# A change to a kernel

A Trainium2 kernel in raw Bass. Each change is traced through the code before it is run; then its result is given, and at the end why.

## The inputs

From the reference program:

~~~python
kernel_name = 'mk_flamingo_gated_d4_seqx_r4_48f84c'
~~~

The reference program's inputs, by name, type and shape:

~~~text
x: float32 [8, 256, 512]
fside_S2_0: float32 [256]
ctx_2048: float32 [8, 256, 512]
mask_SxS2_bc0: bool [256, 256]
mask_BxS2_bk0: bool [8, 256]
g_xattn: float32 [4]
g_ffn: float32 [4]
L0_xattn_k: float32 [32, 512]
L0_ffn_W_up: float32 [2048, 512]
L0_ffn_W_gate: float32 [2048, 512]
L0_ffn_W_down: float32 [512, 2048]
L1_xattn_w: float32 [512]
L1_xattn_u: float32 [512]
L1_ffn_weight: float32 [512, 512]
L1_ffn_scale_weight: float32 [512]
L1_ffn_bias: float32 [512]
L2_xattn_Wq: float32 [512, 512]
L2_xattn_bq: float32 [512]
L2_xattn_Wk: float32 [128, 512]
L2_xattn_bk: float32 [128]
L2_xattn_Wv: float32 [128, 512]
L2_xattn_bv: float32 [128]
L2_xattn_Wo: float32 [512, 512]
L2_xattn_bo: float32 [512]
L2_ffn_W_syn: float32 [2048, 512]
L2_ffn_b_syn: float32 [2048]
L2_ffn_W_out: float32 [512, 2048]
L2_ffn_b_out: float32 [512]
L2_ffn_gamma: float32 [512]
L2_ffn_beta: float32 [512]
L3_xattn_wq: float32 [512, 2048]
L3_xattn_wk: float32 [512, 512]
L3_xattn_wv: float32 [512, 512]
L3_xattn_wo: float32 [2048, 512]
L3_xattn_wk_ctx: float32 [512, 512]
L3_xattn_wv_ctx: float32 [512, 512]
L3_xattn_q_norm_w: float32 [128]
L3_xattn_k_norm_w: float32 [128]
L3_ffn_up_weight: float32 [2048, 512]
L3_ffn_down_weight: float32 [512, 2048]
L3_ffn_up_scale: float32 [2048]
L3_ffn_down_scale: float32 [512]
L3_ffn_output_scale: float32 [1]
~~~

## The kernel

This version passes the check below. Parts that the changes do not touch are left out, as marked.

~~~python
import math
from contextlib import ExitStack
import numpy as np
import concourse.bass as bass
from concourse import mybir
F32 = mybir.dt.float32
F16 = mybir.dt.float16
BF16 = mybir.dt.bfloat16
U8 = mybir.dt.uint8
U16 = mybir.dt.uint16
ALU = mybir.AluOpType
ACT = mybir.ActivationFunctionType
AX = mybir.AxisListType
P = 128
B, S, D = 8, 256, 512
TT = S // P
KD = D // P
E = 2048
KE = E // P
NTILES = B * TT
PAIRS = B // 2
HC, HW = 32, 8
CH = 1024
# ... lines 24 to 27 left out
class Chain:
    def __init__(self, eng, sem):
        self.eng, self.sem, self.total, self.at = eng, sem, 0, None
    def step(self, ins):
        self.total += 1
        ins.then_inc(self.sem, 1)
        return ins
    def settle(self):
        value = self.total if self.at is None else self.at + (self.total - self.start)
        self.eng.wait_ge(self.sem, value)
    def link(self, ins):
        self.step(ins)
        self.settle()
    def enter(self, i, per, trips, first=0):
        self.start, self.per, self.trips = self.total, per, trips
        self.at = i * per + (self.start - first * per)
    def leave(self):
        assert self.total - self.start == self.per, (self.total - self.start, self.per)
        self.total = self.start + self.per * self.trips
# ... lines 47 to 52 stand in the diff
        def sem(name):
            return ctx.enter_context(nc.semaphore(name))
        X = sb("x_stream", [P, NTILES, D])
        area_a = sb("area_a", [P, 12288])
        area_b = sb("area_b", [P, 12288])
        area_c = sb("area_c", [P, 8192])
        area_g = sb("area_g", [P, 5120])
        xn = sb("xn", [P, 2, TT, D])
        xTh = sb("xT_high", [P, 2, KD, S], F16)
        xTl = sb("xT_low", [P, 2, KD, S], F16)
        stage = sb("stage", [P, 2, CH])
        ident = sb("ident", [P, P])
        identb = sb("ident_bf", [P, P], BF16)
        ones = sb("ones", [P, P])
        stats = sb("stats", [P, TT, 6])
        mv = sb("mean_var", [P, TT, 2])
        rstd = sb("rstd", [P, TT])
        half_pow = sb("half_pow", [P, 16])
        eps_col = sb("eps_col", [P, TT])
# ... lines 72 to 77 stand in the diff
            v = area[:, byte // 4:(byte + n + 3) // 4]
            if dt != F32:
                v = v.bitcast(dt)
            if len(shape) == 2:
                v = v.rearrange("p (a b) -> p a b", a=shape[0])
            if len(shape) == 3:
                v = v.rearrange("p (a b c) -> p a b c", a=shape[0], b=shape[1])
            return v
        names = {}
        def S1(name):
            k = names.setdefault(name, len(names))
            return sc[:, k:k + 1]
        sems = {}
        def sig(name):
            if name not in sems:
                sems[name] = sem(name)
            return sems[name]
        def at(i, par, per, k):
            if i is None:
                return k
            return i * (2 * per) + (par * per + k)
        block = ctx.enter_context(nc.Block())
        vT = view(area_b, 0, [KD * B, S]).rearrange("p (k b) s -> p k b s", k=KD)
        cT = view(area_c, 0, [KD * B, S]).rearrange("p (k b) s -> p k b s", k=KD)
        kv = view(area_b, 32768, [2, KD, 512])
        ctx_nat = view(area_g, 0, [2, TT, D])
        toep = view(area_g, 8192, [2, 512])
        skip_prod = view(area_g, 12288, [TT, D])
        conv_tmp = view(area_g, 16384, [2, 512])
# ... lines 107 to 113 left out
        def front_norm(dve, chain, i, par, sub, xi, buf):
# ... lines 115 to 120 left out
            dve.wait_ge(sig("front_rstd"), fcount(i, par, sub, 1, 1))
            for t_ in range(TT):
                nc.vector.tensor_scalar(xn[:, buf, t_, :], X[:, xi * TT + t_, :], mv[:, t_, 0:1], rstd[:, t_:t_ + 1],
                                        ALU.subtract, ALU.mult).then_inc(sig("xn_ready"), 1)
        def front_rstd(pool, pchain, i, par, sub):
            pool.wait_ge(sig("front_stats"), fcount(i, par, sub, TT, TT))
            pchain.link(nc.gpsimd.tensor_tensor(rstd[:, :], mv[:, :, 1], eps_col[:, :], ALU.add))
            nc.gpsimd.tensor_tensor(rstd[:, :], rstd[:, :], half_pow[:, 0:TT], ALU.pow).then_inc(sig("front_rstd"), 1)
        def front_transpose(pe, i, par, sub, buf):
            for t_ in range(TT):
                pe.wait_ge(sig("xn_ready"), fcount(i, par, sub, TT, t_ + 1))
                pe.wait_ge(sig("front_bank_free"), fcount(i, par, sub, TT, t_ + 1))
# ... lines 133 to 135 left out
        def front_high(act, i, par, sub, buf):
            for t_ in range(TT):
                act.wait_ge(sig("xT_ready"), fcount(i, par, sub, TT, t_ + 1))
                nc.scalar.activation(xTh[:, buf, :, t_ * P:(t_ + 1) * P], psum[:, 0, :].rearrange("p (k n) -> p k n", k=KD),
                                     ACT.Copy, scale=LN_SCALE).then_inc(sig("xT_high_ready"), 1)
        def front_low(dve, i, par, sub, buf):
            for t_ in range(TT):
                dve.wait_ge(sig("xT_high_ready"), fcount(i, par, sub - 1, TT, t_ + 1))
                nc.vector.scalar_tensor_tensor(out=xTl[:, buf, :, t_ * P:(t_ + 1) * P],
                                               in0=psum[:, 0, :].rearrange("p (k n) -> p k n", k=KD), scalar=LN_SCALE,
                                               in1=xTh[:, buf, :, t_ * P:(t_ + 1) * P], op0=ALU.mult,
                                               op1=ALU.subtract).then_inc(sig("front_bank_free"), 1)
        def front_done(pe, i, par, sub):
            pe.wait_ge(sig("front_bank_free"), fcount(i, par, sub, TT, TT + 1))
# ... lines 150 to 154 left out
        def add_prep(sub, mats):
            steps = []
            m0 = len(names)
            for k, m in enumerate(mats):
                if m[2] != "sign":
                    for c in range(m[1]):
                        steps.append((len(plan) + len(steps), 1, k, c))
            n1 = len(steps)
            for k, m in enumerate(mats):
                for c in range(m[1]):
                    steps.append((len(plan) + len(steps), 2, k, c))
            plan.extend(steps)
            return mats, steps, n1
        def prep_load(sp, prep):
            mats, steps, n1 = prep
            for j, pas, k, c in steps:
# ... lines 171 to 176 stand in the diff
            scaled = False
            for j, pas, k, c in steps:
                kind = mats[k][2]
                if pas == 2 and kind == "ternary":
                    continue
                if pas == 2 and kind == "split" and not scaled:
                    act.wait_ge(sig("prep_scalars"), NORM_NO[sub])
                    scaled = True
                act.wait_ge(sig(f"stage_loaded{j % 2}"), 16 * (j // 2 + 1))
                if pas == 1:
                    nc.scalar.activation(stage[:, j % 2, :], stage[:, j % 2, :], ACT.Abs if kind == "ternary" else ACT.Square,
                                         accum_out=part[:, col:col + 1]).then_inc(sig("stage_free"), 1)
                    col += 1
                elif kind == "split":
                    nc.scalar.activation(mats[k][3][:, c * CH:(c + 1) * CH], stage[:, j % 2, :], ACT.Copy,
                                         scale=S1(f"s_{mats[k][0]}")).then_inc(sig("prep_high"), 1)
                else:
                    nc.scalar.activation(mats[k][3][:, c * CH:(c + 1) * CH], stage[:, j % 2, :], ACT.Sign).then_inc(sig("stage_free"), 1)
        def prep_dve(dve, chain, prep, sub, hi_count):
            mats, steps, n1 = prep
            if n1:
                dve.wait_ge(sig("stage_free"), steps[0][0] + n1)
                col = 0
                nm = 0
                for m in mats:
                    if m[2] != "sign":
                        chain.step(nc.vector.reduce_sum(sc[:, 80 + nm:81 + nm], part[:, col:col + m[1]], AX.X))
                        col += m[1]
                        nm += 1
                chain.settle()
                nc.vector.tensor_copy(part[:, 24:24 + nm], sc[:, 80:80 + nm]).then_inc(sig("prep_sums"), 1)
                dve.wait_ge(sig("prep_total"), PREP_NO[sub])
                chain.link(nc.vector.tensor_scalar(sc[:, 80:80 + nm], psum[:, 7, 0:nm], 1e-30, None, ALU.max))
                if mats[0][2] == "ternary":
                    for k, m in enumerate(mats):
                        n = P * CH * m[1]
                        chain.step(nc.vector.tensor_scalar(S1(f"mean_{m[0]}"), psum[:, 7, k:k + 1], 1.0 / n, None, ALU.mult))
                        chain.step(nc.vector.tensor_scalar(S1(f"up_{m[0]}"), psum[:, 7, k:k + 1], 0.5 / n, 0.5e-8, ALU.mult, ALU.add))
                        chain.step(nc.vector.tensor_scalar(S1(f"dn_{m[0]}"), psum[:, 7, k:k + 1], -0.5 / n, -0.5e-8, ALU.mult, ALU.add))
                    chain.settle()
                else:
                    nc.vector.tensor_copy(sc[:, 88:88 + nm], sc[:, 80:80 + nm]).then_inc(sig("prep_squares"), 1)
                    dve.wait_ge(sig("prep_roots"), NORM_NO[sub])
                    for k, m in enumerate(mats):
                        chain.step(nc.vector.tensor_scalar(S1(f"s_{m[0]}"), sc[:, 88 + k:89 + k], NORM, None, ALU.mult))
                        chain.step(nc.vector.scalar_tensor_tensor(out=S1(f"inv_{m[0]}"), in0=sc[:, 88 + k:89 + k], scalar=1.0 / NORM,
# ... lines 223 to 228 stand in the diff
                m = mats[k]
                if m[2] == "ternary":
                    dve.wait_ge(sig(f"stage_loaded{j % 2}"), 16 * (j // 2 + 1))
                    chain.link(nc.vector.tensor_scalar(prep_tmp[:, j % 2, :], stage[:, j % 2, :], S1(f"dn_{m[0]}"), None, ALU.is_lt))
                    nc.vector.scalar_tensor_tensor(out=m[3][:, c * CH:(c + 1) * CH], in0=stage[:, j % 2, :],
                                                   scalar=S1(f"up_{m[0]}"), in1=prep_tmp[:, j % 2, :], op0=ALU.is_gt,
                                                   op1=ALU.subtract).then_inc(sig("stage_free"), 1)
                else:
                    hi_count[0] += 1
                    dve.wait_ge(sig("prep_high"), hi_count[0])
                    nc.vector.scalar_tensor_tensor(out=m[4][:, c * CH:(c + 1) * CH], in0=stage[:, j % 2, :],
                                                   scalar=S1(f"s_{m[0]}"), in1=m[3][:, c * CH:(c + 1) * CH], op0=ALU.mult,
                                                   op1=ALU.subtract).then_inc(sig("stage_free"), 1)
        def prep_pe(pe, sub, nm):
            pe.wait_ge(sig("prep_sums"), PREP_NO[sub])
            nc.tensor.matmul(psum[:, 7, 0:nm], ones[:, :], part[:, 24:24 + nm], start=True, stop=True).then_inc(sig("prep_total"), 1)
        def prep_pool(pool, sub, nm):
            pool.wait_ge(sig("prep_squares"), NORM_NO[sub])
            nc.gpsimd.tensor_tensor(sc[:, 88:88 + nm], sc[:, 88:88 + nm], half_pow[:, 0:nm], ALU.pow).then_inc(sig("prep_roots"), 1)
        prep_tmp = view(area_g, 16384, [2, CH], F16)
        def flat(area, byte, n):
            return view(area, byte, [n], F16)
        prep1 = add_prep(1, [("w0_up", 8, "ternary", flat(area_a, 0, 8192), None),
                             ("w0_gate", 8, "ternary", flat(area_a, 16384, 8192), None),
                             ("w0_down", 8, "ternary", flat(area_a, 32768, 8192), None)])
        w0_up = view(area_a, 0, [KD, E], F16)
        w0_gate = view(area_a, 16384, [KD, E], F16)
        w0_down = view(area_a, 32768, [KE, D], F16)
        hTh = view(area_b, 0, [KE, S], F16)
        hTl = view(area_b, 8192, [KE, S], F16)
# ... lines 259 to 264 stand in the diff
                sp.sem_inc(sig(name), n)
            for dst, src in ((ident[:, :], "c_ident"), (block_mask, "c_block"), (skip_col, "skip"), (gates[:, :], "gates")):
                a = t[src]
                sp.dma_start(dst, a.partition_broadcast(P) if src == "gates" else a).then_inc(sig("constants_loaded"), 16)
        def sp_stage0(sp):
            xd = t["x"].rearrange("(n p) d -> p n d", p=P)
            for c in range(4):
                sp.dma_start(X[:, c * 4:(c + 1) * 4, :], xd[:, c * 4:(c + 1) * 4, :]).then_inc(sig("x_loaded"), 16)
            for k in range(KD):
                sp.dma_start(cT[:, k, :, :], t["ctxT"][:, k]).then_inc(sig("ctxT_loaded"), 16)
            cn = t["ctx"].rearrange("(b t p) d -> p b t d", p=P, t=TT)
            with sp.Fori(0, PAIRS) as i:
# ... lines 277 to 286 stand in the diff
                    pc.enter(i, 2, PAIRS) if par == 0 else None
                    front_rstd(pool, pc, i, par, 0)
                    pool.wait_ge(sig(f"ctx_nat_loaded{par}"), i * 16 + 16)
                    for t_ in range(TT):
                        pool.wait_ge(sig("xn_ready"), at(i, par, TT, t_ + 1))
# ... lines 292 to 294 left out
                pc.leave()
            pool.wait_ge(sig("front_bank_free"), 2 * B + 1)
            pool.wait_ge(sig("ctxT_loaded"), 16 * KD)
            with pool.Fori(0, HC // 2) as i:
                for par in range(2):
                    pool.wait_ge(sig("kv_used"), i * 2 + (par + 1))
                    for k in range(KD):
                        cols = bass.ds((i * 2 + par) * HW, HW)
                        nc.gpsimd.tensor_tensor(
                            kv[:, par, k, :].rearrange("p (b i j) -> p b i j", b=B, i=HW),
                            vT[:, k, :, cols].unsqueeze(3).broadcast_to([P, B, HW, HW]),
                            cT[:, k, :, cols].unsqueeze(2).broadcast_to([P, B, HW, HW]), ALU.mult).then_inc(sig("kv_ready"), 1)
        def dve_stage0(dve, dc):
# ... lines 308 to 311 left out
            dc.settle()
            nc.vector.memset(ones[:, :], 1.0).then_inc(sig("tables_ready"), 1)
            dve.wait_ge(sig("gates_ready"), 1)
            dve.wait_ge(sig("x_loaded"), 64)
            with dve.Fori(0, PAIRS) as i:
                dc.enter(i, 8, PAIRS)
                for par in range(2):
                    front_norm(dve, dc, i, par, 0, i * 2 + par, par)
                    for t_ in range(TT):
                        dve.wait_ge(sig("xT_ready"), at(i, par, TT, t_ + 1))
                        nc.vector.tensor_copy(vT[:, :, i * 2 + par, t_ * P:(t_ + 1) * P],
                                              psum[:, 0, :].rearrange("p (k n) -> p k n", k=KD)).then_inc(sig("front_bank_free"), 1)
                    for t_ in range(TT):
                        dve.wait_ge(sig("skip_ps_ready"), at(i, par, TT, t_ + 1 + TT))
                        dc.link(nc.vector.tensor_tensor(conv_tmp[:, t_, :], psum[:, 2 + t_, :], ctx_nat[:, par, t_, :], ALU.mult))
                        xt = X[:, (i * 2 + par) * TT + t_, :]
                        nc.vector.scalar_tensor_tensor(out=xt, in0=conv_tmp[:, t_, :], scalar=gates[:, 0:1], in1=xt,
# ... lines 329 to 352 stand in the diff
                                               op0=ALU.mult, op1=ALU.add).then_inc(sig("conv_added"), 1)
            dve.wait_ge(sig("conv_added"), NTILES)
        def pe_stage0(pe):
            pe.wait_ge(sig("tables_ready"), 1)
            with pe.Fori(0, PAIRS) as i:
                for par in range(2):
                    front_transpose(pe, i, par, 0, par)
                    for t_ in range(TT):
                        pe.wait_ge(sig("skip_prod_ready"), at(i, par, TT, t_ + 1))
                        pe.wait_ge(sig("skip_added"), at(i, par, TT, t_ + 1 + TT))
# ... lines 363 to 368 stand in the diff
                    for m in range(KD):
                        pe.wait_ge(sig("kv_ready"), at(i, par, KD, m + 1))
                        pe.wait_ge(sig("y_drained"), at(i, par, KD, m + 1))
                        for k in range(m + 1):
                            last = nc.tensor.matmul(psum[:, 4 * par + m, :], toep[:, par, (m - k) * P:(m - k + 1) * P],
                                                    kv[:, par, k, :], start=(k == 0), stop=(k == m))
                        last.then_inc(sig("y_ready"), 1)
                    pe.wait_ge(sig("y_ready"), at(i, par, KD, KD))
                    pe.sem_inc(sig("kv_used"), 1)
            pe.wait_ge(sig("conv_reduced"), HC)
            for n in range(NTILES):
                if n >= 4:
                    pe.wait_ge(sig("conv_added"), n - 3)
                for k in range(KD):
                    last = nc.tensor.transpose(psum[:, 2 + n % 4, k * P:(k + 1) * P],
                                               vT[:, k, n // TT, (n % TT) * P:(n % TT + 1) * P], ident[:, :])
                last.then_inc(sig("conv_T"), 1)
        def act_stage0(act):
            act.wait_ge(sig("constants_loaded"), 64)
            nc.scalar.activation(gates[:, :], gates[:, :], ACT.Tanh).then_inc(sig("gates_ready"), 1)
# ... lines 389 to 398 stand in the diff
            front_rstd(pool, pc, None, 0, 1)
            with pool.Fori(0, PAIRS) as i:
                pc.enter(i, 2, PAIRS)
                for par in range(2):
# ... lines 403 to 409 stand in the diff
                for t_ in range(TT):
                    if j == 0:
                        pe.wait_ge(sig("ffn0_added"), at(i, par, TT, t_ + 1))
                    if t_ == 0:
                        pe.wait_ge(sig("hid_low_ready"), at(i, par, NJ, j + 1))
                    for k in (2 * j, 2 * j + 1):
                        for n, h in enumerate((hTh, hTl)):
                            last = nc.tensor.matmul(psum[:, 6 + t_, :], h[:, k, t_ * P:(t_ + 1) * P], w0_down[:, k, :],
# ... lines 418 to 420 left out
            with pe.Fori(0, PAIRS) as i:
                for par in range(2):
                    front_done(pe, i, par, 1)
                    for j in range(NJ):
                        pe.wait_ge(sig("hid_ready"), at(i, par, NJ, j + 1))
                        for side, w in ((0, w0_up), (1, w0_gate)):
                            bank = 2 + 2 * (j % 2) + side
                            for m in (2 * j, 2 * j + 1):
                                out = psum[:, bank, (m % 2) * S:(m % 2 + 1) * S]
                                for k in range(KD):
                                    for n, xt in enumerate((xTh, xTl)):
                                        last = nc.tensor.matmul(out, w[:, k, m * P:(m + 1) * P], xt[:, par, k, :],
                                                                start=(k == 0 and n == 0), stop=(k == KD - 1 and n == 1))
                            last.then_inc(sig("up_gate_ready"), 1)
                        if j >= 2:
                            down(i, par, j - 2)
                        if j == 4:
                            front_transpose(pe, i, par + 1, 1, 1 - par)
# ... lines 439 to 445 stand in the diff
                for par in range(2):
                    for j in range(NJ):
                        act.wait_ge(sig("up_gate_ready"), at(i, par, 2 * NJ, 2 * j + 1))
                        nc.scalar.activation(th[:, j % 2, :], psum[:, 2 + 2 * (j % 2), :], ACT.Tanh,
                                             scale=S1("half_up")).then_inc(sig("tanh_ready"), 1)
                        if j == 4:
                            front_high(act, i, par + 1, 1, 1 - par)
                        act.wait_ge(sig("hid_ready"), at(i, par, NJ, j + 3))
# ... lines 454 to 460 stand in the diff
            dc.settle()
# ... lines 462 to 467 stand in the diff
            with dve.Fori(0, PAIRS) as i:
                dc.enter(i, 20, PAIRS)
                for par in range(2):
                    front_norm(dve, dc, i, par + 1, 1, following(i, par), 1 - par)
                    for j in range(NJ):
# ... lines 473 to 481 left out
                        nc.vector.scalar_tensor_tensor(out=hTl[:, 2 * j:2 * j + 2, :],
                                                       in0=hid[:, j % 2, :].rearrange("p (m s) -> p m s", m=2),
                                                       scalar=2.0 ** -26, in1=hTh[:, 2 * j:2 * j + 2, :], op0=ALU.mult,
                                                       op1=ALU.subtract).then_inc(sig("hid_low_ready"), 1)
                    for t_ in range(TT):
                        xt = X[:, (i * 2 + par) * TT + t_, :]
# ... lines 488 to 517 left out
        def pool_stage2(pool, pc):
            with pool.Fori(0, PAIRS) as i:
                pc.enter(i, 2, PAIRS)
                for par in range(2):
                    pool.wait_ge(sig("wkv_no_ready"), at(i, par, 1, 1))
                    nc.gpsimd.tensor_tensor(wk_d[:, 0], wk_o[:, :, 0:S], wk_no, ALU.subtract).then_inc(sig("wkv_d_ready"), 1)
                    nc.gpsimd.tensor_tensor(wk_d[:, 1], wk_uk, wk_no, ALU.subtract).then_inc(sig("wkv_d_ready"), 1)
                    nc.gpsimd.tensor_tensor(wk_d[:, 3], wk_k, wk_o[:, :, 1:S + 1], ALU.subtract).then_inc(sig("wkv_d_ready"), 1)
# ... lines 526 to 550 left out
        def dve_stage2(dve, dc):
# ... lines 552 to 556 left out
            with dve.Fori(0, PAIRS) as i:
                dc.enter(i, 38, PAIRS)
                for par in range(2):
# ... lines 560 to 569 left out
                    for k in range(KD):
                        nc.vector.scalar_tensor_tensor(out=wk_d[:, 2, k, :], in0=wk_o[:, k, 0:S], scalar=sc[:, W0 + k:W0 + k + 1],
                                                       in1=wk_o[:, k, 1:S + 1], op0=ALU.add,
                                                       op1=ALU.subtract).then_inc(sig("wkv_d2_ready"), 1)
# ... lines 574 to 643 left out
        def act_stage3(act):
            act.wait_ge(sig("raw34_scaled"), 1)
            for m, (name, n) in enumerate(PARTS34):
                o = offs34[name]
                nc.scalar.activation(square_junk[:, 0:n], raw34[:, o:o + n], ACT.Square,
                                     accum_out=part[:, m:m + 1]).then_inc(sig("square34_ready"), 1)
# ... lines 650 to 654 left out
            with act.Fori(0, PAIRS) as i:
                for par in range(2):
                    front_high(act, i, par + 1, 3, 1 - par)
        def norms(dve, dc, sub, mats, source, col):
            nm = len(mats)
            nc.vector.tensor_copy(part[:, 24:24 + nm], source).then_inc(sig("prep_sums"), 1)
            dve.wait_ge(sig("prep_total"), PREP_NO[sub])
            dc.link(nc.vector.tensor_scalar(sc[:, 80:80 + nm], psum[:, 7, 0:nm], 1e-30, None, ALU.max))
            nc.vector.tensor_copy(sc[:, 88:88 + nm], sc[:, 80:80 + nm]).then_inc(sig("prep_squares"), 1)
            dve.wait_ge(sig("prep_roots"), NORM_NO[sub])
            for k, m in enumerate(mats):
# ... lines 666 to 668 left out
            dc.settle()
        def dve_stage3(dve, dc):
            dve.wait_ge(sig("raw34_loaded"), 16 * 6)
            w = raw34[:, 0:KD * D].rearrange("p (k n) -> p k n", k=KD)
            dc.step(nc.vector.tensor_tensor(w, w, w1_scale.unsqueeze(1).broadcast_to([P, KD, D]), ALU.mult))
            dc.settle()
# ... lines 675 to 681 stand in the diff
            for m, (name, n) in enumerate(PARTS34):
                o = offs34[name]
                dve.wait_ge(sig("high34_ready"), m + 1)
                nc.vector.scalar_tensor_tensor(out=w34l[:, o:o + n], in0=raw34[:, o:o + n], scalar=S1(f"s_{name}"),
                                               in1=w34h[:, o:o + n], op0=ALU.mult, op1=ALU.subtract).then_inc(sig("low34_ready"), 1)
            dve.wait_ge(sig("low34_ready"), 3)
            with dve.Fori(0, PAIRS) as i:
                dc.enter(i, 8, PAIRS)
                for par in range(2):
                    front_norm(dve, dc, i, par + 1, 3, following(i, par), 1 - par)
                    front_low(dve, i, par + 1, 3, 1 - par)
                    for t_ in range(TT):
                        xt = X[:, (i * 2 + par) * TT + t_, :]
# ... lines 695 to 697 left out
                    for t_ in range(TT):
                        xt = X[:, (i * 2 + par) * TT + t_, :]
                        dve.wait_ge(sig("ffn1_added"), at(i, par, TT, t_ + 1 + TT))
                        dc.step(nc.vector.tensor_tensor(xt, xt, ffn1_bias, ALU.add))
                dc.leave()
# ... lines 703 to 794 left out
            def step(i, where):
                for par in range(2):
                    final = where == PAIRS - 1 and par == 1
                    for t_ in range(TT):
                        st = 2 * par + t_
                        max_row(i, st, 1)
                        if t_ == 0 and not (where == PAIRS - 1):
                            sp.wait_ge(sig("ctx_part_low_ready"), at(i, par, 1, 2))
                            sp.dma_start(cb, t["ctxT"][:, :, i * 2 + (par + 2), :]).then_inc(sig("ctx_part_loaded"), 16)
                        if t_ == 0 and not final:
                            keys_everywhere(i, par + 1)
                        if not (final and t_ == 1):
                            max_row(i, st + 1, 0)
# ... lines 808 to 816 left out
            def step(i, where):
                for par in range(2):
                    for t_ in range(TT):
                        st = 2 * par + t_
                        if t_ == 1 and not (where == PAIRS - 1 and par == 1):
                            front_rstd(pool, pc, i, par + 2, 4)
                        if not (where == 0 and st == 0):
                            bias(i, st - 1)
# ... lines 825 to 1027 left out
        def act_stage4(act):
# ... lines 1029 to 1032 left out
            def k_high(i, par):
# ... lines 1034 to 1036 left out
                nc.scalar.activation(dst, k_nat.unsqueeze(2).broadcast_to([P, TT * G2, 2, HD2]), ACT.Copy).then_inc(sig("k4_high_ready"), 1)
# ... lines 1038 to 1075 left out
            for n, (b_, w) in enumerate(((b2_q, D), (b2_kv, 2 * P))):
                nc.scalar.activation(square_junk4[:, 0:w], b_, ACT.Square, accum_out=part[:, 8 + n:9 + n]).then_inc(sig("bound_sums_ready"), 1)
# ... lines 1078 to 1092 left out
            def step(i, where):
                for par in range(2):
                    final = where == PAIRS - 1 and par == 1
                    for t_ in range(TT):
                        st = 2 * par + t_
                        prev = not (where == 0 and st == 0)
                        more = not (final and t_ == 1)
                        for u in range(G2):
                            if u == 0:
                                max_out(i, st, 1)
                            if t_ == 0 and not final:
                                if u == 2:
                                    k_high(i, par + 1)
                                if u == 3:
                                    q_high(i, st + 2)
                            if t_ == 0 and u == 3:
                                x_high(i, par + 1, 1)
                            if t_ == 0 and not final and u == 4:
                                k_even(i, par + 1)
                            if t_ == 1 and not final:
                                if u == 2:
                                    q_high(i, st + 2)
                                if u == 3 and where != PAIRS - 1:
                                    split_ctx(i, par + 2)
                                if u == 4:
                                    q_even(i, st + 2, 0)
                            if u == 5 and more:
                                max_out(i, st + 1, 0)
                            if not final:
                                if u == 6:
                                    q_even(i, st + 2, t_)
                                if u == 7:
                                    if t_ == 0:
                                        q_even(i, st + 2, 1)
                                    else:
                                        x_high(i, par + 2, 0)
                            if prev:
                                if u == 1:
                                    o_out(i, st - 1, 1)
                                if u == 3:
                                    oT_out(i, st - 1)
                            if u == 5:
                                o_out(i, st, 0)
                            exps(i, st, u)
# ... lines 1137 to 1139 left out
        def dve_stage4(dve, dc):
            def low_ctx(i, par):
                dve.wait_ge(sig("ctx_part_high_ready"), at(i, par, 1, 1))
                nc.vector.scalar_tensor_tensor(out=cl, in0=cb, scalar=S1("s_ctx"), in1=ch, op0=ALU.mult,
                                               op1=ALU.subtract).then_inc(sig("ctx_part_low_ready"), 1)
# ... lines 1145 to 1155 left out
            def k_low(i, par):
# ... lines 1157 to 1159 left out
                nc.vector.tensor_tensor(k_stack[:, :, :, HD2:2 * HD2].rearrange("p t g d -> p (t g) d"), k_nat,
                                        k_stack[:, :, :, 0:HD2].rearrange("p t g d -> p (t g) d"), ALU.subtract).then_inc(sig("k4_stacked"), 1)
# ... lines 1162 to 1165 left out
            def q_low(i, st):
                dve.wait_ge(sig("q4_high_ready"), nth(i, st, 1, 1))
                nc.vector.tensor_tensor(q_stack[:, :, 2 * HD2:3 * HD2], q_nat.rearrange("p (h d) -> p h d", h=H2),
                                        q_stack[:, :, 0:HD2], ALU.subtract).then_inc(sig("q4_stacked"), 1)
# ... lines 1170 to 1184 left out
            def x_scale(i, par, xi):
                dve.wait_ge(sig("front_rstd"), fcount(i, par, 4, 1, 1))
                for t_ in range(TT):
                    nc.vector.tensor_scalar(xn[:, par % 2, t_, :], X[:, xi * TT + t_, :], mv[:, t_, 0:1], rstd[:, t_:t_ + 1],
                                            ALU.subtract, ALU.mult).then_inc(sig("xn_ready"), 1)
            def x_low(i, par, t_):
                dve.wait_ge(sig("xT_high_ready"), fcount(i, par, 3, TT, t_ + 1))
                nc.vector.scalar_tensor_tensor(out=xTl[:, par % 2, :, t_ * P:(t_ + 1) * P],
                                               in0=psum[:, 0, :].rearrange("p (k n) -> p k n", k=KD), scalar=LN_SCALE,
                                               in1=xTh[:, par % 2, :, t_ * P:(t_ + 1) * P], op0=ALU.mult,
                                               op1=ALU.subtract).then_inc(sig("front_bank_free"), 1)
            def maxima(i, st, u):
                dve.wait_ge(sig("s4_ready"), nth(i, st, G2, u + 1))
                src = psum[:, 2:4, :].rearrange("p a (h k) -> p (a h) k", h=2)
                nc.vector.tensor_reduce(max4[:, st % 2, 4 * u:4 * u + 4], src, AX.X, ALU.max, negate=True).then_inc(sig("max4_ready"), 1)
            def o_norm(i, st, hf):
# ... lines 1201 to 1204 left out
                nc.vector.tensor_tensor(o_nat[:, hf * 256:(hf + 1) * 256].rearrange("p (g h d) -> p h g d", g=4, h=4), src[:, :, :, 0:HD2],
                                        rsum4.unsqueeze(3).broadcast_to([P, 4, 4, HD2]), ALU.mult).then_inc(sig("o4_nat_ready"), 1)
# ... lines 1207 to 1473 left out
        def act_stage5(act):
            act.wait_ge(sig("tables_loaded"), 128)
            act.wait_ge(sig("weights5_tables"), 1)
            nc.scalar.activation(z5[0][:, 0, :], b5_syn, ACT.Square, accum_out=part[:, 27:28]).then_inc(sig("bound_sums_ready"), 1)
            prep_act(act, prep5, 5, None)
            def compare(b, k, t_):
# ... lines 1480 to 1486 left out
                nc.scalar.activation(junk5[t_], z5[b % 3][:, t_, :], ACT.Sign, bias=fine5[:, par, t_:t_ + 1], scale=-1.0,
                                     accum_out=signs5[:, t_:t_ + 1]).then_inc(sig("count5_ready"), 1)
# ... lines 1489 to 1506 left out
        def dve_stage5(dve, dc):
# ... lines 1508 to 1530 left out
            dve.wait_ge(sig("stage_free"), len(plan5))
# ... lines 1532 to 1574 left out
            def low(b, n):
                t_, c = divmod(n, 4)
                dve.wait_ge(sig("h5_high_ready"), 8 * b + n + 1)
                nc.vector.scalar_tensor_tensor(out=h5l[t_][:, 4 * c:4 * c + 4, :], in0=psum[:, 4 + n % 2, :].rearrange("p (k q) -> p k q", k=4),
                                               scalar=S1("k5"), in1=h5h[t_][:, 4 * c:4 * c + 4, :], op0=ALU.mult,
                                               op1=ALU.subtract).then_inc(sig("h5_low_ready5"), 1)
# ... lines 1581 to 1587 left out
            def x_scale(b, xi):
                dve.wait_ge(sig("front_rstd"), fcount(0, b, 5, 1, 1))
                for t_ in range(TT):
                    nc.vector.tensor_scalar(xn[:, b % 2, t_, :], X[:, xi * TT + t_, :], mv[:, t_, 0:1], rstd[:, t_:t_ + 1],
                                            ALU.subtract, ALU.mult).then_inc(sig("xn_ready"), 1)
# ... lines 1593 to 1595 left out
            def x_low(b, t_):
                dve.wait_ge(sig("xT_high_ready"), fcount(0, b, 4, TT, t_ + 1))
                nc.vector.scalar_tensor_tensor(out=xTl[:, b % 2, :, t_ * P:(t_ + 1) * P],
                                               in0=psum[:, 0, :].rearrange("p (k n) -> p k n", k=KD), scalar=LN_SCALE,
                                               in1=xTh[:, b % 2, :, t_ * P:(t_ + 1) * P], op0=ALU.mult,
                                               op1=ALU.subtract).then_inc(sig("front_bank_free"), 1)
# ... lines 1602 to 1608 left out
            def y_scale(b, t_):
                dve.wait_ge(sig("rstd5_ready"), b * TT + t_ + 1)
                nc.vector.tensor_scalar(y5[:, t_, :], y5[:, t_, :], mv5[:, t_, 0:1], rstd5[:, t_:t_ + 1],
                                        ALU.subtract, ALU.mult).then_inc(sig("scaled5_ready"), 1)
# ... lines 1613 to 1806 left out
        def act_stage6(act):
            prep_act(act, prep6, 6, None)
            act.wait_ge(sig("weights_ready"), 3)
            with act.Fori(0, PAIRS) as i:
                for par in range(2):
# ... lines 1812 to 1830 left out
                    for t_ in range(TT):
# ... lines 1832 to 1841 left out
                        for h in range(H3):
# ... lines 1843 to 1847 left out
                            nc.scalar.activation(p6[:, h % 2, 0:nk], psum[:, 2 + h % 2, 0:nk], ACT.Exp, bias=nmax6[:, h % 2:h % 2 + 1],
                                                 scale=-1.0, accum_out=sum6[:, h:h + 1]).then_inc(sig("p6_ready"), 1)
# ... lines 1850 to 1853 left out
        def dve_stage6(dve, dc):
# ... lines 1855 to 1869 left out
            dve.wait_ge(sig("stage_free"), prep6[1][-1][0] + 1)
# ... lines 1871 to 1887 left out
            with dve.Fori(0, PAIRS) as i:
                dc.enter(i, PER6, PAIRS)
                for par in range(2):
                    dve.wait_ge(sig("ctx_part_high_ready"), at(i, par, 1, B + 1))
                    nc.vector.scalar_tensor_tensor(out=cl6, in0=cb6, scalar=S1("s_ctx"), in1=ch6, op0=ALU.mult,
                                                   op1=ALU.subtract).then_inc(sig("ctx_part_low_ready"), 1)
# ... lines 1894 to 1938 left out
        def sp_stage7(sp):
# ... lines 1940 to 1945 left out
            with sp.Fori(0, PAIRS) as i:
                for par in range(2):
                    sp.wait_ge(sig("skip_added"), at(i, par, TT, TT + 2 * TT + TT * B))
                    xo = t["out"].rearrange("(b t p) d -> p b t d", p=P, t=TT)
                    sp.dma_start(xo[:, i * 2 + par], X[:, bass.ds((i * 2 + par) * TT, TT), :]).then_inc(sig("stored"), 16)
# ... lines 1951 to 1993 left out
        def act_stage7(act):
            act.wait_ge(sig("tables_loaded"), 272)
            nc.scalar.activation(part[:, 0:KE], up_scale, ACT.Square, accum_out=part[:, 24:25]).then_inc(sig("bound_sums_ready"), 1)
# ... lines 1997 to 2012 left out
        def dve_stage7(dve, dc):
# ... lines 2014 to 2024 left out
            dve.wait_ge(sig("stage_free"), prep7[1][-1][0] + 1)
            nc.vector.tensor_copy(part[:, 30:31], S1("y7")).then_inc(sig("weights_ready"), 1)
            with dve.Fori(0, PAIRS) as i:
                dc.enter(i, 4, PAIRS)
                for par in range(2):
                    front_norm(dve, dc, i, par + 1, 7, following(i, par), 1 - par)
                    for j in range(NJ):
# ... lines 2032 to 2034 left out
                        nc.vector.tensor_tensor(hTl7[:, 2 * j:2 * j + 2, :], hid7[:, j % 2, :].rearrange("p (m s) -> p m s", m=2),
                                                hTh7[:, 2 * j:2 * j + 2, :], ALU.subtract).then_inc(sig("hid_low_ready"), 1)
# ... lines 2037 to 2074 left out
def rope_table():
# ... lines 2076 to 2079 left out
    tab = np.stack([np.cos(ang), np.sin(ang) * sign], 1).astype(np.float32)
    return np.ascontiguousarray(tab.reshape(TT, P, 2, P).transpose(1, 0, 2, 3))
def kernel(**inputs):
    import concourse.bacc as bacc
    from concourse.bass_utils import run_bass_kernel_spmd
    a = {k: np.asarray(v) for k, v in inputs.items()}
    def packed(w):
        return np.ascontiguousarray(w.reshape(-1, P, w.shape[1]).transpose(1, 0, 2).reshape(P, -1))
    q = np.arange(P)
    ctx = a["ctx_2048"]
    kpad = np.zeros((HC, P - 1 + D), np.float32)
    kpad[:, P - 1:] = a["L0_xattn_k"]
    toeplitz = np.ascontiguousarray(np.lib.stride_tricks.sliding_window_view(kpad, D, axis=1)[:, ::-1])
    arrays = {
        "x": a["x"].reshape(-1, D),
        "ctx": ctx.reshape(-1, D),
        "ctxT": np.ascontiguousarray(ctx.reshape(B, S, KD, P).transpose(3, 2, 0, 1)),
        "toeplitz": toeplitz,
        "skip": np.ascontiguousarray(a["fside_S2_0"].reshape(TT, P).T),
        "gates": np.concatenate([a["g_xattn"], a["g_ffn"]]),
        "c_ident": np.eye(P, dtype=np.float32),
# ... lines 2101 to 2107 stand in the diff
        "w2_kv": packed(np.concatenate([a["L2_xattn_Wk"], a["L2_xattn_Wv"]], 0).T), "w2_o": packed(a["L2_xattn_Wo"].T),
        "b2_q": a["L2_xattn_bq"], "b2_kv": np.concatenate([a["L2_xattn_bk"], a["L2_xattn_bv"]]), "b2_o": a["L2_xattn_bo"],
        "mask_q": np.ascontiguousarray(a["mask_SxS2_bc0"].reshape(2 * TT, P // 2, S).transpose(1, 0, 2)),
        "mask_bT": np.ascontiguousarray(a["mask_BxS2_bk0"].reshape(B * TT, P).T),
        "c_eye": np.ascontiguousarray(np.tile((60000.0 * np.eye(P // 2)).astype(np.float16), (1, 2 * 32))),
        "w2_syn": packed(a["L2_ffn_W_syn"].T), "w2_out": packed(a["L2_ffn_W_out"].T), "b2_syn": a["L2_ffn_b_syn"],
        "b2_out": a["L2_ffn_b_out"], "gamma": a["L2_ffn_gamma"], "beta": a["L2_ffn_beta"],
        "w3_q": packed(a["L3_xattn_wq"]), "w3_k": packed(a["L3_xattn_wk"]), "w3_v": packed(a["L3_xattn_wv"]),
        "w3_kc": packed(a["L3_xattn_wk_ctx"]), "w3_vc": packed(a["L3_xattn_wv_ctx"]), "w3_o": packed(a["L3_xattn_wo"]),
        "qn_w": a["L3_xattn_q_norm_w"], "kn_w": a["L3_xattn_k_norm_w"],
        "w3_up": packed(a["L3_ffn_up_weight"].T), "w3_down": packed(a["L3_ffn_down_weight"].T),
        "up_scale": np.ascontiguousarray(a["L3_ffn_up_scale"].reshape(KE, P).T), "down_scale": a["L3_ffn_down_scale"],
# ... lines 2120 to 2130 left out
~~~

## The check

Each version is built for the chip and then run in the instruction-level simulator with its race detector on. The run must end, and the outputs must be finite and agree with the reference within bounds. A version can fail by a data race, a semaphore race, a deadlock, NaN or inf, wrong values, a read of memory that it has not written, or a refusal by the build. The simulator fills memory that was never written with NaN and refuses most reads of bytes that still belong to an earlier tile.

## Change 1, to the kernel above

~~~diff
--- before.py
+++ after.py
@@ -47,6 +47,8 @@
         self.at = None
 def build(nc, t):
     ctx = ExitStack()
+    for n, name in enumerate(("w0_up", "w0_gate", "w0_down")):
+        t[name] = t["w0"][:, n * KD * E:(n + 1) * KD * E]
     with ctx:
         def sb(name, shape, dt=F32):
             return ctx.enter_context(nc.sbuf_tensor(name, shape, dt))
@@ -72,6 +74,7 @@
         gates = sb("gates", [P, 8])
         sc = sb("scalars", [P, 96])
         part = sb("partial_sums", [P, 32])
+        ctx_sums = sb("ctx_sums", [P, KD])
         psum = ctx.enter_context(nc.psum_tensor("psum", [P, 8, 512], F32))
         def view(area, byte, shape, dt=F32):
             n = int(np.prod(shape)) * (4 if dt == F32 else 1 if dt == U8 else 2)
@@ -171,6 +174,19 @@
                 if j >= 2:
                     sp.wait_ge(sig("stage_free"), j - 1)
                 sp.dma_start(stage[:, j % 2, :], t[mats[k][0]][:, c * CH:(c + 1) * CH]).then_inc(sig(f"stage_loaded{j % 2}"), 16)
+        def prep_sums(act, prep):
+            mats, steps, n1 = prep
+            def load(j, k, c):
+                if j >= 2:
+                    act.wait_ge(sig("stage_free"), j - 1)
+                act.dma_start(stage[:, j % 2, :], t[mats[k][0]][:, c * CH:(c + 1) * CH]).then_inc(sig(f"stage_loaded{j % 2}"), 16)
+            for col, (j, pas, k, c) in enumerate(steps[:n1]):
+                if col == 0:
+                    load(j, k, c)
+                if col + 1 < n1:
+                    load(*steps[col + 1][:1], *steps[col + 1][2:])
+                act.wait_ge(sig(f"stage_loaded{j % 2}"), 16 * (j // 2 + 1))
+                nc.scalar.activation(stage[:, j % 2, :], stage[:, j % 2, :], ACT.Abs, accum_out=part[:, col:col + 1]).then_inc(sig("stage_free"), 1)
         def prep_act(act, prep, sub, hi_count):
             mats, steps, n1 = prep
             col = 0
@@ -223,6 +239,8 @@
                                                                   in1=sc[:, 80 + k:81 + k], op0=ALU.mult, op1=ALU.mult))
                     chain.settle()
                     nc.vector.tensor_copy(part[:, 24:25], part[:, 24:25]).then_inc(sig("prep_scalars"), 1)
+            if sub == 1:
+                return
             for j, pas, k, c in steps:
                 if pas == 1 or mats[k][2] == "sign":
                     continue
@@ -259,6 +277,9 @@
         th = view(area_b, 16384, [2, 512])
         act_a = view(area_b, 20480, [2, 512])
         hid = view(area_b, 24576, [2, 512])
+        CHUNKS0 = prep1[2]
+        w0_flat = flat(area_a, 0, CHUNKS0 * CH)
+        flags0 = view(area_g, 0, [2, CH], F16)
         def sp_constants(sp):
             for name, n in (("front_bank_free", 1), ("skip_ps_ready", TT), ("skip_added", 2 * TT), ("kv_used", 2),
                             ("y_drained", 2 * KD)):
@@ -277,10 +298,14 @@
                 for par in range(2):
                     sp.wait_ge(sig("skip_added"), at(i, par, TT, TT))
                     sp.dma_start(ctx_nat[:, par], cn[:, i * 2 + par]).then_inc(sig(f"ctx_nat_loaded{par}"), 16)
-            with sp.Fori(0, HC // 2) as i:
-                for par in range(2):
-                    sp.wait_ge(sig("kv_used"), i * 2 + (par + 1))
-                    sp.dma_start(toep[:, par, :], t["toeplitz"][i * 2 + par]).then_inc(sig(f"toep_loaded{par}"), 16)
+            for first, last_, loads in ((0, CHUNKS0 // 2, True), (CHUNKS0 // 2, HC // 2, False)):
+                with sp.Fori(first, last_) as i:
+                    for par in range(2):
+                        sp.wait_ge(sig("kv_used"), i * 2 + (par + 1))
+                        sp.dma_start(toep[:, par, :], t["toeplitz"][i * 2 + par]).then_inc(sig(f"toep_loaded{par}"), 16)
+                        if loads:
+                            sp.wait_ge(sig("stage_free"), i * 2 + (CHUNKS0 - 1 + par))
+                            sp.dma_start(stage[:, par, :], t["w0"][:, bass.ds((i * 2 + par) * CH, CH)]).then_inc(sig(f"stage_loaded{par}"), 16)
         def pool_stage0(pool, pc):
             with pool.Fori(0, PAIRS) as i:
                 for par in range(2):
@@ -329,24 +354,36 @@
                                                        op0=ALU.mult, op1=ALU.add).then_inc(sig("skip_added"), 1)
                 dc.leave()
             dve.wait_ge(sig("skip_added"), 2 * TT + TT * B)
-            with dve.Fori(0, HC // 2) as i:
-                dc.enter(i, 6, HC // 2)
-                for par in range(2):
-                    for m in range(KD):
-                        cols = bass.ds((i * 2 + par) * HW, HW)
-                        tmp = conv_tmp[:, m % 2, :]
-                        dve.wait_ge(sig("y_ready"), at(i, par, KD, m + 1))
-                        nc.vector.tensor_tensor(
-                            tmp.rearrange("p (b i j) -> p b i j", b=B, i=HW),
-                            psum[:, 4 * par + m, :].rearrange("p (b i j) -> p b i j", b=B, i=HW),
-                            cT[:, m, :, cols].unsqueeze(3).broadcast_to([P, B, HW, HW]), ALU.mult).then_inc(sig("y_drained"), 1)
-                        dve.wait_ge(sig("y_drained"), at(i, par, KD, m + 1 + 2 * KD))
-                        r = nc.vector.reduce_sum(vT[:, m, :, cols], tmp.rearrange("p (b i j) -> p b j i", b=B, i=HW), AX.X)
-                        if m == KD - 1:
-                            r.then_inc(sig("conv_reduced"), 1)
-                        else:
-                            dc.step(r)
-                dc.leave()
+            prep_dve(dve, dc, prep1, 1, None)
+            nc.vector.tensor_copy(part[:, 30:31], gates[:, 0:1]).then_inc(sig("tables_ready"), 1)
+            def conv_out(i, par):
+                for m in range(KD):
+                    cols = bass.ds((i * 2 + par) * HW, HW)
+                    tmp = conv_tmp[:, m % 2, :]
+                    dve.wait_ge(sig("y_ready"), at(i, par, KD, m + 1))
+                    nc.vector.tensor_tensor(
+                        tmp.rearrange("p (b j i) -> p b i j", b=B, i=HW),
+                        psum[:, 4 * par + m, :].rearrange("p (b i j) -> p b i j", b=B, i=HW),
+                        cT[:, m, :, cols].unsqueeze(3).broadcast_to([P, B, HW, HW]), ALU.mult).then_inc(sig("y_drained"), 1)
+                    dve.wait_ge(sig("y_drained"), at(i, par, KD, m + 1 + 2 * KD))
+                    r = nc.vector.reduce_sum(vT[:, m, :, cols], tmp.rearrange("p (b j i) -> p b j i", b=B, i=HW), AX.X)
+                    if m == KD - 1:
+                        r.then_inc(sig("conv_reduced"), 1)
+                    else:
+                        dc.step(r)
+            def ternary(i, par, name):
+                dve.wait_ge(sig(f"stage_loaded{par}"), i * 16 + (16 * (CHUNKS0 // 2) + 16))
+                dc.link(nc.vector.tensor_scalar(flags0[:, par, :], stage[:, par, :], S1(f"dn_{name}"), None, ALU.is_lt))
+                nc.vector.scalar_tensor_tensor(out=w0_flat[:, bass.ds((i * 2 + par) * CH, CH)], in0=stage[:, par, :], scalar=S1(f"up_{name}"),
+                                               in1=flags0[:, par, :], op0=ALU.is_gt, op1=ALU.subtract).then_inc(sig("stage_free"), 1)
+            for n, name in enumerate(("w0_up", "w0_gate", "w0_down", None)):
+                with dve.Fori(4 * n, 4 * n + 4) as i:
+                    dc.enter(i, 6 if name is None else 8, 4, 4 * n)
+                    for par in range(2):
+                        conv_out(i, par)
+                        if name is not None:
+                            ternary(i, par, name)
+                    dc.leave()
             for n in range(NTILES):
                 dve.wait_ge(sig("conv_T"), n + 1)
                 nc.vector.scalar_tensor_tensor(out=X[:, n, :], in0=psum[:, 2 + n % 4, :], scalar=gates[:, 0:1], in1=X[:, n, :],
@@ -363,6 +400,8 @@
                         nc.tensor.matmul(psum[:, 2 + t_, :], skip_mat[:, t_, :], skip_prod[:, t_, :], start=True,
                                          stop=True).then_inc(sig("skip_ps_ready"), 1)
             pe.wait_ge(sig("skip_added"), 2 * TT + TT * B)
+            prep_pe(pe, 1, 3)
+            pe.wait_ge(sig("tables_ready"), 2)
             with pe.Fori(0, HC // 2) as i:
                 for par in range(2):
                     pe.wait_ge(sig(f"toep_loaded{par}"), i * 16 + 16)
@@ -389,10 +428,10 @@
             act.wait_ge(sig("ctxT_loaded"), 16 * KD)
             for k in range(KD):
                 nc.scalar.activation(view(area_a, 8192 + 8192 * k, [2048]), cT[:, k].rearrange("p b s -> p (b s)"), ACT.Square,
-                                     accum_out=part[:, 16 + k:17 + k]).then_inc(sig("ctx_squares_ready"), 1)
+                                     accum_out=ctx_sums[:, k:k + 1]).then_inc(sig("ctx_squares_ready"), 1)
+            prep_sums(act, prep1)
         NJ = KE // 2
         def sp_stage1(sp):
-            prep_load(sp, prep1)
             sp.sem_inc(sig("hid_ready"), 2)
             sp.sem_inc(sig("ffn0_added"), TT)
         def pool_stage1(pool, pc):
@@ -403,7 +442,6 @@
                     front_rstd(pool, pc, i, par + 1, 1)
                 pc.leave()
         def pe_stage1(pe):
-            prep_pe(pe, 1, 3)
             pe.wait_ge(sig("weights_ready"), 1)
             front_transpose(pe, None, 0, 1, 0)
             def down(i, par, j):
@@ -439,7 +477,6 @@
                     down(i, par, NJ - 2)
                     down(i, par, NJ - 1)
         def act_stage1(act):
-            prep_act(act, prep1, 1, None)
             front_high(act, None, 0, 1, 0)
             act.wait_ge(sig("weights_ready"), 1)
             with act.Fori(0, PAIRS) as i:
@@ -454,7 +491,6 @@
                         nc.scalar.activation(hTh[:, 2 * j:2 * j + 2, :], hid[:, j % 2, :].rearrange("p (m s) -> p m s", m=2),
                                              ACT.Copy, scale=2.0 ** -26).then_inc(sig("hid_high_ready"), 1)
         def dve_stage1(dve, dc):
-            prep_dve(dve, dc, prep1, 1, None)
             dc.step(nc.vector.tensor_scalar(S1("half_up"), S1("mean_w0_up"), 1e-8, 0.5 / LN_SCALE, ALU.add, ALU.mult))
             dc.link(nc.vector.tensor_scalar(S1("ffn0"), S1("mean_w0_up"), 1e-8, 8.0, ALU.add, ALU.mult))
             dc.step(nc.vector.tensor_scalar(part[:, 30:31], S1("mean_w0_gate"), 1e-8, S1("ffn0"), ALU.add, ALU.mult))
@@ -462,6 +498,7 @@
             dc.link(nc.vector.tensor_scalar(part[:, 31:32], S1("mean_w0_down"), 1e-8, part[:, 30:31], ALU.add, ALU.mult))
             dc.link(nc.vector.tensor_tensor(S1("ffn0"), part[:, 31:32], gates[:, 4:5], ALU.mult))
             dve.wait_ge(sig("stage_free"), len(prep1[1]))
+            dc.settle()
             nc.vector.tensor_copy(part[:, 30:31], S1("ffn0")).then_inc(sig("weights_ready"), 1)
             front_norm(dve, dc, None, 0, 1, 0, 0)
             front_low(dve, None, 0, 1, 0)
@@ -675,7 +712,7 @@
             nc.vector.tensor_scalar(ffn1_bias, ffn1_bias, gates[:, 5:6], None, ALU.mult).then_inc(sig("raw34_scaled"), 1)
             dve.wait_ge(sig("square34_ready"), 3)
             dve.wait_ge(sig("ctx_squares_ready"), KD)
-            dc.link(nc.vector.reduce_sum(part[:, 3:4], part[:, 16:16 + KD], AX.X))
+            dc.link(nc.vector.reduce_sum(part[:, 3:4], ctx_sums[:, :], AX.X))
             norms(dve, dc, 3, [m for m, _ in PARTS34] + ["ctx"], part[:, 0:4], 0)
             nc.vector.scalar_tensor_tensor(out=S1("ffn1"), in0=S1("inv_w1"), scalar=1.0 / LN_SCALE, in1=gates[:, 5:6],
                                            op0=ALU.mult, op1=ALU.mult).then_inc(sig("prep_scalars"), 1)
@@ -2101,7 +2138,7 @@
         "c_block": (q[:, None] // HW == q[None, :] // HW).astype(np.float32),
         "c_tri": np.where(q[None, :] > q[:, None], np.float32(NEG), np.float32(0)),
         "c_rope": rope_table(),
-        "w0_up": packed(a["L0_ffn_W_up"].T), "w0_gate": packed(a["L0_ffn_W_gate"].T), "w0_down": packed(a["L0_ffn_W_down"].T),
+        "w0": np.concatenate([packed(a["L0_ffn_W_up"].T), packed(a["L0_ffn_W_gate"].T), packed(a["L0_ffn_W_down"].T)], 1),
         "wkv_w": np.ascontiguousarray(a["L1_xattn_w"].reshape(KD, P).T), "wkv_u": np.ascontiguousarray(a["L1_xattn_u"].reshape(KD, P).T),
         "w1": packed(a["L1_ffn_weight"].T), "w1_scale": a["L1_ffn_scale_weight"], "w1_bias": a["L1_ffn_bias"],
         "w2_q": packed(a["L2_xattn_Wq"].T),
~~~

### Trace

1. Hunks in order.
- `t["w0_*"]` become slices of one DRAM input `w0`, 8192 columns each.
- New SBUF tile `ctx_sums` [P, 4].
- New `prep_sums`: ScalarE loads `stage` and runs Abs into `part[:, 0:24]`; uses `stage_loaded0/1`, `stage_free`.
- `prep_dve` returns early for `sub == 1`.
- `CHUNKS0` = 24; `w0_flat` = area_a bytes 0..49152 as fp16; `flags0` = area_g bytes 0..4096.
- SP convolution loop split into trips 0..11 (with `stage` loads) and 12..15.
- VectorE stage 0: `prep_dve`, a copy into `part[:, 30:31]` raising `tables_ready`, `tmp` relaid, `ternary`, four loops of four trips.
- TensorE stage 0: `prep_pe` (bank 7), wait `tables_ready` >= 2.
- ScalarE stage 0: sums go to `ctx_sums`, then `prep_sums`.
- Stage 1 loses `prep_load`, `prep_pe`, `prep_act`, `prep_dve`; `dc.settle()` added.
- Stage 3 reads `ctx_sums`; the host concatenates `w0`.

2. Pass 1 on ScalarE, j = 0..23. Column 0 issues load 0, load 1, waits `stage_loaded0` >= 16, Abs 0. Column 1 issues load 2 behind `stage_free` >= 1, raised by Abs 0 on slot 0. It then waits `stage_loaded1` >= 16. Column 2 issues load 3 behind `stage_free` >= 2, then waits `stage_loaded0` >= 32. Column 22 issues load 23 behind 22. Column 23 waits 16·12 = 192. Each slot semaphore has one DMA in flight, and both end at 192 with `stage_free` at 24. The argument `load(*steps[col+1][:1], *steps[col+1][2:])` gives (j, k, c) as required.

3. Pass 2 loads on SP. Chunk c = 2i + par waits `stage_free` >= 23 + c. For c = 0 that is 23: Abs 0..22, which includes Abs 22, the last user of slot 0. Could another engine supply the 23rd increment? `ternary` increments only after `prep_dve`'s wait for 24, so it cannot. For c = 1 the wait is 24 (Abs 23, slot 1). For c = 2 it is 25, `ternary` of chunk 0. For c = 23 it is 46, `ternary` of chunk 21. This equals the old j − 1 with j = 24 + c.

4. `ternary` waits i·16 + 208: 208 at i = 0 and 384 at i = 11, that is 192 plus one load per trip. The final `stage_free` is 48, matching `len(prep1[1])`. Names by trip: i = 0..3 chunks 0..7 (up), 4..7 gate, 8..11 down. Chunk 8 lands at byte 16384 = `w0_gate`, chunk 16 at 32768 = `w0_down`.

5. Deadlock across SP, TensorE and VectorE. SP order: toep 0, stage 0, toep 1, stage 1, toep 2 (needs `kv_used` >= 3, TensorE finishing column 0), stage 2 (needs `ternary` 0). `ternary` 0 follows `conv_out` 0, which needs only toep 0, and stage 0. TensorE column c waits on `y_drained` of column c − 2. Toep c sits behind stage c − 1, which needs `ternary` c − 3. Every edge between columns points to an earlier column. TensorE's start needs `prep_sums`, then `tables_ready` >= 2. VectorE supplies both after ScalarE's 24 steps, which depend only on `constants_loaded`, `ctxT_loaded` and ScalarE's own loads. No cycle forms.

6. Chain count. `conv_out` steps 3 times, `ternary` links once: 2·4 = 8 per trip, 6 without `ternary`. `enter(i, 8, 4, 4n)` gives `at` = start at i = 4n, and `leave` adds 8·4. The link at par 0 waits start + 4, covering three reduces and the compare. The counts agree.

7. Bank 7. `prep_pe` writes `psum[:, 7, 0:3]` after `prep_sums`; VectorE reads it after `prep_total`, then `chain.settle()`. Does the convolution's first write to bank 7 (par 1, m 3) meet those reads? TensorE waits `tables_ready` >= 2, raised by the copy issued after that settle. The first increment was consumed by TensorE's opening wait, and the second cannot precede it. `ones` is covered by that opening wait. `PREP_NO[1]` stands in left-out lines, but no other prep precedes this one.

8. `part[:, 30:31]`. The new copy writes it in stage 0; stage 1 writes it again with the `mean_w0_gate` step. VectorE never waits on `tables_ready` 2 itself. The chain is: copy, `tables_ready`, TensorE matmul, `y_ready`, VectorE wait in `conv_out`. That orders it through semaphores. `part[:, 24:27]` is written after the settle and read by TensorE after `prep_sums`. The context sums formerly in 16..19 now sit in `ctx_sums`, clear of Abs columns 0..23.

9. area_a, Square junk. ScalarE writes bytes 8192..40960 in stage 0; `ternary` writes over them from chunk 4. The Squares raise `ctx_squares_ready`, and ScalarE does not wait on it before Abs 0. Are they complete before `ternary`? The Trainium skill, "PSUM — Partial Sum Buffer", states that the ScalarE queue is strict FIFO and that engine-attached updates fire on completion. VectorE waits for Abs 23, which is 24 instructions and 23 own-semaphore waits later on that queue. The page does not state completion order outright for ScalarE, so this rests on FIFO plus `stage_free` >= 24.

10. area_a bytes 0..8192. The junk starts at 8192, which raises the question of what holds the first 8 KiB. `skip_mat`, `block_mask` and `skip_col` are placed in left-out lines. Their printed reader is the skip matmul, which precedes `skip_ps_ready`, and VectorE waits for that before `skip_added` reaches 2·TT + TT·B = 20. `ternary` comes after `dve.wait_ge(sig("skip_added"), 20)`, so that use is finished.

11. `flags0` overlays `ctx_nat[:, 0]` (bytes 0..4096). The last DMA there (batch 6) is read by VectorE and GpSimd in the skip phase. GpSimd's read feeds `skip_prod_ready`, the matmul and `skip_added`, all before the wait for 20. It is clear of `toep` (8192..12288) and `conv_tmp` (16384..20480). Slot reuse: the compare of chunk c + 2 overwrites what chunk c's `scalar_tensor_tensor` read. Its wait on `stage_loaded` follows SP's wait `stage_free` >= 25 + c, raised by that instruction, so the overwrite is ordered.

12. `tmp` layout. The write view `"p (b j i) -> p b i j"` puts element (b, i, j) at b·64 + j·8 + i. The read view (b, j, i) reduces over the innermost i, giving [P, B, j] as before. One PSUM input, three free dims, fp32. Reuse of `tmp` slot m % 2 keeps the old waits unchanged; the `ternary` link only adds one.

13. New operands. `out=w0_flat[:, bass.ds(...)]` is fp16 in SBUF at a register offset that is a multiple of 2048 bytes; all inputs start at partition 0. The DMAs from ScalarE and SP are fp32 to fp32 without cast, which the Trainium skill, "DMA: Bandwidth & Descriptors", allows on both. `Fori` with a non-zero start is new; `at(i, …)` uses the absolute i throughout.

14. Removed stage 1 blocks. TensorE still waits `weights_ready` >= 1, raised after `dve.wait_ge(sig("stage_free"), 48)`. ScalarE's `front_high` waits `xT_ready`. The means are settled in stage 0, and `dc.settle()` covers the `part[:, 30:31]` rewrite. `ctx_sums` is read after `ctx_squares_ready` >= 4. Whatever separates stages stands in left-out lines.

15. No printed count disagrees and no cycle appears. The riskiest new access is `ternary`'s write over the Square junk in area_a, closed by `dve.wait_ge(sig("stage_free"), steps[0][0] + n1)` in `prep_dve`. Next come bank 7, closed by `tables_ready` >= 2, and SP's wait for 23 while ScalarE still increments. A pass is expected, with a data race the likeliest alternative.

Verdict before the run: it passes the check (chance of passing: 66 in 100).

### Result

The version passed the check. It also gave the right result on a Trainium2 chip.

## Why change 1 passed

A near version read memory that it had not written, or went out of bounds:

~~~text
RuntimeError: Attempt to read data for sbuf tensor partial_sums (id: 25) accessed memory that's uninitialized
~~~

From that version to this one:

~~~diff
--- before.py
+++ after.py
@@ -356,5 +356,5 @@
             dve.wait_ge(sig("skip_added"), 2 * TT + TT * B)
             prep_dve(dve, dc, prep1, 1, None)
-            nc.vector.tensor_copy(part[:, 30:31], part[:, 30:31]).then_inc(sig("tables_ready"), 1)
+            nc.vector.tensor_copy(part[:, 30:31], gates[:, 0:1]).then_inc(sig("tables_ready"), 1)
             def conv_out(i, par):
                 for m in range(KD):
~~~

The easiest place to break was the signal added after `prep_dve(dve, dc, prep1, 1, None)`: a one-column copy whose job is to raise `tables_ready` to 2, so that the convolution's write to bank 7 follows VectorE's reads of `psum[:, 7, ...]`. Its source must already be written. The rule is the check's: the simulator refuses most reads of unwritten memory, such as this copy's, even where the value is unused.

The near version copied `part[:, 30:31]` onto itself. Up to that point the printed code writes `part` in columns 0..23 (the Abs `accum_out`) and 24..26 (`tensor_copy(part[:, 24:24 + nm], ...)`, nm = 3). The next printed write of column 30 is the `mean_w0_gate` step in `dve_stage1`. The message names `partial_sums` but no column or instruction; the copy is the one line that differs and the version with the other source passes, so it is the reader.

This version reads `gates[:, 0:1]`, loaded by `sp_constants`, rewritten by the Tanh and ordered by `dve.wait_ge(sig("gates_ready"), 1)`. The like self-copy `tensor_copy(part[:, 24:25], part[:, 24:25])` in the passing kernel is safe because the `prep_sums` copy wrote column 24 earlier.

On a chip the self-copy would likely be harmless, since stage 1 overwrites column 30 before reading it (not run). The chip run of this version was right.

The trace in hindsight. The counts of steps 2 to 7 hold on recount (192, 208, 384, 46, 48; 8 and 6). Step 9 is false in "23 own-semaphore waits": `prep_sums` waits on `stage_free` for j = 2..23, 22 times. Step 13's "`Fori` with a non-zero start is new" holds only for the printed lines: `Chain.enter` already took `first=0` before the change, so left-out loops may start above zero. Step 14 credits the added `dc.settle()`, but it repeats a wait: the `dc.link` into `S1("ffn0")` just before it already waited for the same total. Step 8 checked the copy's destination, not its source `gates[:, 0:1]`, where the near version failed; `gates_ready` closes it. Step 15 therefore ranked other risks first. Steps 7 (`PREP_NO[1]`), 10 (`skip_mat`) and 14 (stage separation) rested on left-out lines; step 9 on ScalarE completion order. The pass settles, for the simulator, the Square junk overwrite, the non-zero `Fori` start and SP's wait for 23.

To carry over. When an instruction is added or moved earlier just to carry a semaphore increment, check that the bytes it reads have been written by that point and that a wait orders the write; a self-copy of a scratch column is a read.
